# Output bias folded into the value-by-Wo product through the PE, and the second layernorm's normalise moved from VectorE to ScalarE, with the loads, semaphores and Pool steps around them

A Trainium2 kernel in raw Bass, reviewed for correctness before it was run.

## The reference

~~~python
import numpy as np
import jax
import jax.numpy as jnp
def _softmax(x, axis=-1):
    return jax.nn.softmax(x, axis=axis)
def _gelu(x):
    return jax.nn.gelu(x, approximate=True)
def _silu(x):
    return jax.nn.silu(x)
def _sigmoid(x):
    return jax.nn.sigmoid(x)
def _layernorm(x, axis=-1, eps=1e-05):
    m = jnp.mean(x, axis=axis, keepdims=True)
    v = jnp.var(x, axis=axis, keepdims=True)
    return (x - m) / jnp.sqrt(v + eps)
def _scatter_add(tgt, idx, src, axis=0):
    return tgt.at[idx].add(src)
def _segment_sum(src, seg, n):
    return jax.ops.segment_sum(src, seg, n)
kernel_name = 'mk_xattn_ffn_d1_seqx_r4_268c5f'
def setup_inputs(seed: int=0):
    np.random.seed(seed)
    _w = jnp.asarray
    def _rec_inputs():
        import jax
        import jax.numpy as jnp
        _rk = jax.random.key(seed)
        x = -0.0002928 + 1 * jax.random.normal(jax.random.fold_in(_rk, 1), (2, 1024, 256), jnp.float32)
        _lenS = 1024 - jax.random.randint(jax.random.fold_in(_rk, 7), (2,), 0, max(1, 1024 // 4) + 1, jnp.int32)
        _lenS2 = 77 - jax.random.randint(jax.random.fold_in(_rk, 8), (2,), 0, max(1, 77 // 4) + 1, jnp.int32)
        _ctx_1024P = jax.random.normal(jax.random.fold_in(_rk, 11), (2, 16, 256), jnp.float32)
        _ctx_1024c = jax.random.dirichlet(jax.random.fold_in(_rk, 511), 0.3 * jnp.ones((16,), jnp.float32), (2, 77))
        _ctx_1024t = jnp.einsum('bsk,bkd->bsd', _ctx_1024c, _ctx_1024P)
        _ctx_1024t = _ctx_1024t * jax.lax.rsqrt(jnp.mean(jnp.square(_ctx_1024t)) + 1e-12) * 0.953939
        ctx_1024 = -1.39393e-06 + 0.999914 * (_ctx_1024t + 0.3 * jax.random.normal(jax.random.fold_in(_rk, 611), (2, 77, 256), jnp.float32))
        _validS = jnp.arange(1024)[None, :] < _lenS[:, None]
        _validS2 = jnp.arange(77)[None, :] < _lenS2[:, None]
        _causal = jnp.tril(jnp.ones((1024, 1024), dtype=bool))
        mask_BxSxS2_bk1 = jnp.broadcast_to(_validS2[:, None, :], (2, 1024, 77))
        return (x, ctx_1024, mask_BxSxS2_bk1)
    x, ctx_1024, mask_BxSxS2_bk1 = _rec_inputs()
    def _L0_xattn_setup():
        import jax, jax.numpy as jnp
        import numpy as np
        DIM = 256
        HEADS = 16
        DIM_HEAD = 64
        INNER = HEADS * DIM_HEAD
        B, N = (2, 512)
        key = jax.random.key(seed)
        ks = jax.random.split(key, 8)
        q = jax.random.normal(ks[0], (B, N, DIM), dtype=jnp.float32)
        k = jax.random.normal(ks[1], (B, N, DIM), dtype=jnp.float32)
        v = jax.random.normal(ks[2], (B, N, DIM), dtype=jnp.float32)
        causal = jnp.triu(jnp.ones((N, N), dtype=jnp.bool_), k=1)
        mask = jnp.broadcast_to(causal, (B, N, N))
        s = 0.02
        Wq = jax.random.normal(ks[3], (DIM, INNER), dtype=jnp.float32) * s
        Wk = jax.random.normal(ks[4], (DIM, INNER), dtype=jnp.float32) * s
        Wv = jax.random.normal(ks[5], (DIM, INNER), dtype=jnp.float32) * s
        Wo = jax.random.normal(ks[6], (INNER, DIM), dtype=jnp.float32) * s
        bo = jnp.zeros((DIM,), dtype=jnp.float32)
        return {'q': q, 'k': k, 'v': v, 'mask': mask, 'Wq': Wq, 'Wk': Wk, 'Wv': Wv, 'Wo': Wo, 'bo': bo}
    _L0_xattn_all = _L0_xattn_setup()
    _L0_xattn_in = {k: v for k, v in _L0_xattn_all.items() if k in ('Wq', 'Wk', 'Wv', 'Wo', 'bo')}
    del _L0_xattn_all
    def _L0_ffn_setup():
        import jax, jax.numpy as jnp
        import numpy as np
        TOP_K = 2
        ROUTE_SCALE = 1.0
        EPS = 1e-20
        key = jax.random.key(seed)
        ks = jax.random.split(key, 8)
        dim, hid, E, X = (256, 704, 8, 1)
        std = 0.02
        x = jax.random.normal(ks[0], (2, 512, dim), dtype=jnp.float32)
        w1 = jax.random.normal(ks[1], (E, hid, dim), dtype=jnp.float32) * std
        w2 = jax.random.normal(ks[2], (E, dim, hid), dtype=jnp.float32) * std
        w3 = jax.random.normal(ks[3], (E, hid, dim), dtype=jnp.float32) * std
        new_w1 = jax.random.normal(ks[4], (X, hid, dim), dtype=jnp.float32) * std
        new_w2 = jnp.zeros((X, dim, hid), dtype=jnp.float32)
        new_w3 = jax.random.normal(ks[5], (X, hid, dim), dtype=jnp.float32) * std
        gate_weight = jax.random.normal(ks[6], (E, dim), dtype=jnp.float32) * std
        new_gate_weight = jax.random.normal(ks[7], (X, dim), dtype=jnp.float32) * std
        gate_bias = jnp.zeros((X,), dtype=jnp.float32)
        return dict(x=x, w1=w1, w2=w2, w3=w3, new_w1=new_w1, new_w2=new_w2, new_w3=new_w3, gate_weight=gate_weight, new_gate_weight=new_gate_weight, gate_bias=gate_bias)
    _L0_ffn_all = _L0_ffn_setup()
    _L0_ffn_in = {k: v for k, v in _L0_ffn_all.items() if k in ('w1', 'w2', 'w3', 'new_w1', 'new_w2', 'new_w3', 'gate_weight', 'new_gate_weight', 'gate_bias')}
    del _L0_ffn_all
    return {'x': x, 'ctx_1024': ctx_1024, 'mask_BxSxS2_bk1': mask_BxSxS2_bk1, 'L0_xattn_Wq': _L0_xattn_in['Wq'], 'L0_xattn_Wk': _L0_xattn_in['Wk'], 'L0_xattn_Wv': _L0_xattn_in['Wv'], 'L0_xattn_Wo': _L0_xattn_in['Wo'], 'L0_xattn_bo': _L0_xattn_in['bo'], 'L0_ffn_w1': _L0_ffn_in['w1'], 'L0_ffn_w2': _L0_ffn_in['w2'], 'L0_ffn_w3': _L0_ffn_in['w3'], 'L0_ffn_new_w1': _L0_ffn_in['new_w1'], 'L0_ffn_new_w2': _L0_ffn_in['new_w2'], 'L0_ffn_new_w3': _L0_ffn_in['new_w3'], 'L0_ffn_gate_weight': _L0_ffn_in['gate_weight'], 'L0_ffn_new_gate_weight': _L0_ffn_in['new_gate_weight'], 'L0_ffn_gate_bias': _L0_ffn_in['gate_bias']}
def reference(x, ctx_1024, mask_BxSxS2_bk1, L0_xattn_Wq, L0_xattn_Wk, L0_xattn_Wv, L0_xattn_Wo, L0_xattn_bo, L0_ffn_w1, L0_ffn_w2, L0_ffn_w3, L0_ffn_new_w1, L0_ffn_new_w2, L0_ffn_new_w3, L0_ffn_gate_weight, L0_ffn_new_gate_weight, L0_ffn_gate_bias):
    import jax
    import jax.numpy as jnp
    def _L0_xattn_ref(q, k, v, mask, Wq, Wk, Wv, Wo, bo):
        import jax, jax.numpy as jnp
        import numpy as np
        DIM = 256
        HEADS = 16
        DIM_HEAD = 64
        INNER = HEADS * DIM_HEAD
        B, N = (2, 512)
        h, d = (HEADS, DIM_HEAD)
        scale = d ** (-0.5)
        b, n, _ = q.shape
        def heads_split(x):
            return x.reshape(b, -1, h, d).transpose(0, 2, 1, 3)
        qh = heads_split(q @ Wq)
        kh = heads_split(k @ Wk)
        vh = heads_split(v @ Wv)
        dots = jnp.einsum('bhid,bhjd->bhij', qh, kh) * scale
        mask_value = -jnp.finfo(dots.dtype).max
        dots = jnp.where(mask[:, None, :, :], mask_value, dots)
        attn = jax.nn.softmax(dots, axis=-1)
        out = jnp.einsum('bhij,bhjd->bhid', attn, vh)
        out = out.transpose(0, 2, 1, 3).reshape(b, n, h * d)
        out = out @ Wo + bo
        return out
    def _L0_ffn_ref(x, w1, w2, w3, new_w1, new_w2, new_w3, gate_weight, new_gate_weight, gate_bias):
        import jax, jax.numpy as jnp
        import numpy as np
        TOP_K = 2
        ROUTE_SCALE = 1.0
        EPS = 1e-20
        bs, slen, dim = x.shape
        x_flat = x.reshape(-1, dim)
        ew1 = jnp.concatenate([w1, new_w1], axis=0)
        ew2 = jnp.concatenate([w2, new_w2], axis=0)
        ew3 = jnp.concatenate([w3, new_w3], axis=0)
        gate = jnp.concatenate([gate_weight, new_gate_weight], axis=0)
        e_orig = w1.shape[0]
        e_tot = gate.shape[0]
        bias = jnp.concatenate([jnp.zeros((e_orig,), x.dtype), gate_bias])
        scores = jax.nn.sigmoid((x_flat @ gate.T + bias).astype(jnp.float32))
        top_scores, selected = jax.lax.top_k(scores, TOP_K)
        top_scores = top_scores / (jnp.sum(top_scores, axis=-1, keepdims=True) + EPS)
        top_scores = top_scores * ROUTE_SCALE
        onehot = jax.nn.one_hot(selected, e_tot, dtype=jnp.float32)
        cw = jnp.einsum('tk,tke->te', top_scores, onehot)
        out = jnp.zeros_like(x_flat)
        for e in range(e_tot):
            h = jax.nn.silu(x_flat @ ew1[e].T) * (x_flat @ ew3[e].T)
            out = out + cw[:, e:e + 1] * (h @ ew2[e].T)
        return out.reshape(bs, slen, dim)
    x = x + _L0_xattn_ref(_layernorm(x, axis=-1), ctx_1024, ctx_1024, mask_BxSxS2_bk1, L0_xattn_Wq, L0_xattn_Wk, L0_xattn_Wv, L0_xattn_Wo, L0_xattn_bo)
    x = x + _L0_ffn_ref(_layernorm(x, axis=-1), L0_ffn_w1, L0_ffn_w2, L0_ffn_w3, L0_ffn_new_w1, L0_ffn_new_w2, L0_ffn_new_w3, L0_ffn_gate_weight, L0_ffn_new_gate_weight, L0_ffn_gate_bias)
    return x
_drawn_inputs = setup_inputs
def setup_inputs(seed=0):
    import zlib
    import numpy as np
    out = dict(_drawn_inputs(seed))
    spreads = {'L0_xattn_bo': (0.0, 0.1), 'L0_ffn_new_w2': (0.0, 0.273)}
    factors = {'L0_xattn_Wq': 6.908,
     'L0_xattn_Wk': 6.908,
     'L0_ffn_w1': 2.95,
     'L0_ffn_w2': 2.789,
     'L0_ffn_w3': 2.767}
    for name, (base, spread) in spreads.items():
        noise = np.random.default_rng([zlib.crc32(name.encode()), seed]).standard_normal(out[name].shape)
        drawn = base * np.exp(spread * noise) if base else spread * noise
        out[name] = jnp.asarray(drawn.astype(out[name].dtype))
    for name, factor in factors.items():
        out[name] = (out[name] * factor).astype(out[name].dtype)
    return out
~~~

## The kernel before

This version passed the check below.

Parts that the change does not touch are left out, as marked.

~~~python
from contextlib import ExitStack
import itertools
import numpy as np
import concourse.bass as bass
from concourse import mybir
F32, F16, BF16 = mybir.dt.float32, mybir.dt.float16, mybir.dt.bfloat16
I32, U32, U8 = mybir.dt.int32, mybir.dt.uint32, mybir.dt.uint8
ALU = mybir.AluOpType
ACT = mybir.ActivationFunctionType
AX = mybir.AxisListType
P = 128
B, N, D = 2, 1024, 256
T = B * N
J = 77
HEADS, DH = 16, 64
INNER = HEADS * DH
HJ = HEADS * J
HJP = 1280
NCH = HJP // P
PAIRS = HEADS // 2
PJ = 2 * J
KD = D // P
E9 = 9
HID = 704
HC = 6
HB = 2 * HID // P
HCUT = HID // P * P
NT = T // P
TPB = NT // B
NF = (2 * T - E9) // P + E9
TR = T + 2 * P
W13C = KD * 2 * HID
WC = W13C + HC * D
EARLY = 7
SLOTS = 3
# ... lines 36 to 38 left out
FAR = 65536.0
QC = WC // 4
SC_H = [6, 6, 4]
LN_EPS = 1e-5
SP_P, SP_B, SP_W = 1024.0, 64.0, 64.0
MASKED = -3.0e38
Z_ONE = 16.635532
C_ID, C_TRI, C_IOTA, C_LT, C_TOK, C_P = 0, 128, 256, 384, 465, 481
C_ALL = 483
def at_least(eng, sem, n):
    if n > 0:
        eng.wait_ge(sem, n)
def build(nc, x, ctxT, mask, wq, wk, wv, wo, bo, wt, gate, gbias, consts, out):
    with ExitStack() as ctx:
        def sb(name, shape, dt):
            return ctx.enter_context(nc.sbuf_tensor(name, shape, dt))
        def sem(name):
            return ctx.enter_context(nc.semaphore(name))
        def sems(name, n):
            return [sem(f"{name}{k}") for k in range(n)]
        acc = out
        xn2_rows = nc.dram_tensor("xn2_rows", [TR, D], F32, kind="Internal").ap()
        w_all = sb("w_all", [P, E9 * 2 * WC], F16)
        con = sb("con", [P, C_ALL], F32)
        idb = sb("idb", [P, P], BF16)
        trib = sb("trib", [P, P], BF16)
        onesb = sb("onesb", [P, P], BF16)
        iota16 = sb("iota16", [P, P], F16)
        bo_b = sb("bo_b", [P, D], F32)
        gb_b = sb("gb_b", [P, E9], F32)
        gate_sb = sb("gate_sb", [P, KD, E9], F32)
        mv_all = sb("mv_all", [P, NT, 2], F32)
        rstd_all = sb("rstd_all", [P, NT], F32)
        nmr_all = sb("nmr_all", [P, NT], F32)
        st_all = sb("st_all", [P, 4, 6], F32)
        mhalf = sb("mhalf", [P, NT], F32)
        eps = sb("eps", [P, 1], F32)
        lg = sb("lg", [P, NT, E9], F32)
        idx_all = sb("idx_all", [P, NF], U32)
        cw_all = sb("cw_all", [P, NF], F32)
        eid = sb("eid", [P, NF], I32)
        stage = sb("stage", [P, SLOTS, QC], F32)
        WORK = 37328
        work = sb("work", [P, WORK], mybir.dt.uint8)
        ps = ctx.enter_context(nc.psum_tensor("ps", [P, 8, 512], F32))
        def view(base, off, shape, dt):
            n = int(np.prod(shape)) * mybir.dt.size(dt)
# ... lines 86 to 90 left out
        LATE = EARLY * 2 * WC
        late = w_all[:, LATE:]
        def lview(off, shape, dt):
            n = int(np.prod(shape)) * mybir.dt.size(dt)
# ... lines 95 to 124 left out
        ROUTE = o
        xbuf, o = view(work, o, [2, D], F32)
        xnb, o = view(work, o, [2, D], F32)
        ROUTE_MID = o
        ebuf0, o = view(work, o, [HJP], F32)
        ROUTE_END = o
# ... lines 131 to 185 left out
        R = {}
# ... lines 187 to 195 left out
        ]:
            if name == "sel":
                assert o <= ROUTE_MID, (o, ROUTE_MID)
            if name == "slot":
                R["ecmp"], _ = view(work, o, [NF2, E9], F32)
            if name == "u1":
                R["ueq2"], o2 = view(work, o, [2, NT, NF2], F16)
            R[name], o = view(work, o, shape, dt)
            o = (o + 3) // 4 * 4
        assert max(o, o2) <= ROUTE_END, (o, o2, ROUTE_END)
        con_in, bc_in, ctx_in, mask_in = (sem(n) for n in ("con_in", "bc_in", "ctx_in", "mask_in"))
        wk_in, wq_in, wv_in = sems("wk_in", 2), sems("wq_in", 4), sems("wv_in", 2)
        wo_in, xall_in, half_mm = sems("wo_in", 2), sems("xall_in", 3), sem("half_mm")
        setup = sem("setup")
        cpy = sem("cpy")
        mask_ok = sem("mask_ok")
        stats1, stat1_ok, rstd1 = sem("stats1"), sem("stat1_ok"), sem("rstd1")
        vz_ok, kv_mm, k_ok = (sem(n) for n in ("vz_ok", "kv_mm", "k_ok"))
        v_half = sems("v_half", 2)
        a_mm, a_hi_ok, a_lo_ok = sem("a_mm"), sem("a_hi_ok"), sem("a_lo_ok")
        b_mm, b_hi_ok, b_lo_ok = sem("b_mm"), sem("b_hi_ok"), sem("b_lo_ok")
        w_in = sems("w_in", SLOTS)
        w_sc_ok, w_hi_ok, w_lo_ok = sem("w_sc_ok"), sem("w_hi_ok"), sem("w_lo_ok")
        x_in, xr_in = sems("x_in", 2), sems("xr_in", 2)
        x1_out, xn2_out, xn2_late = sems("x1_out", 2), sems("xn2_out", 2), sems("xn2_late", 2)
        xn_ok, xt_mm, xh_ok, xl_ok, sc_mm = (sem(n) for n in ("xn_ok", "xt_mm", "xh_ok", "xl_ok", "sc_mm"))
        max_ok, sub_ok, exp_ok, sum_ok, rec_ok, norm_ok = (sem(n) for n in (
            "max_ok", "sub_ok", "exp_ok", "sum_ok", "rec_ok", "norm_ok"))
        pt_mm, ph_ok, pl_ok, out_mm, xb_ok, x1_ok = (sem(n) for n in ("pt_mm", "ph_ok", "pl_ok", "out_mm", "xb_ok", "x1_ok"))
        st_ok, mv_ok, ve_ok, rstd_ok, xn2_ok = (sem(n) for n in ("st_ok", "mv_ok", "ve_ok", "rstd_ok", "xn2_ok"))
        xn2t_mm, xn2t_ok, gate_mm, lg_ok = (sem(n) for n in ("xn2t_mm", "xn2t_ok", "gate_mm", "lg_ok"))
        rt = sem("rt")
        cut_ok, max8_ok = sem("cut_ok"), sem("max8_ok")
        x0_mm, x0h_ok, x0l_ok = sem("x0_mm"), sem("x0h_ok"), sem("x0l_ok")
        s16_ok, rank_mm, top_ok, sig_ok, v1_ok, u1_ok, v2_ok, map_mm, idx_ok, eid_ok, tab_ok, held_ok = (sem(n) for n in (
            "s16_ok", "rank_mm", "top_ok", "sig_ok", "v1_ok", "u1_ok", "v2_ok", "map_mm", "idx_ok", "eid_ok", "tab_ok", "held_ok"))
        zero_ok, zero_out, clear = sem("zero_ok"), sem("zero_out"), sem("clear")
        g_in, s_out = sems("g_in", 2), sems("s_out", 2)
        fxh_ok, fxl_ok, w13_mm, silu_ok, h_ok = (sem(n) for n in (
            "fxh_ok", "fxl_ok", "w13_mm", "silu_ok", "h_ok"))
        hh_ok, hl_ok, w2_mm, y_ok = (sem(n) for n in ("hh_ok", "hl_ok", "w2_mm", "y_ok"))
        xt_in, ht_in = sems("xt_in", 2), sems("ht_in", 2)
        xv = x.rearrange("(i p) d -> i p d", p=P)
        LAG_OUT, LAG_X1, LAG_XN2, LAG_G = 2, 3, 4, 5
        W_STEP = 2
        W_PRE = 4
        WARM, WARM_IDS, WARM_OUT = 40, 30, 16
        def on(s, lag):
            return 0 <= s - lag < NT
        def cap(n):
            return min(n, NT)
        F_FIRST, F_LAST = -3, NF + 5
        Y_BANKS = (7, 4)
# ... lines 249 to 254 left out
        W_LAST = W_STEP + 2 * EARLY - W_PRE // 2
# ... lines 256 to 263 left out
        def w_chunk(c, plane):
            q = w_place(c)
            off = (q // 4) * 2 * WC + plane * WC + (q % 4) * QC
            return w_all[:, off:off + QC]
        def stored(eng, i):
            if i < 0:
                return
# ... lines 271 to 276 left out
        def chunk_heads(c, r):
            base = r * PAIRS * J
            lo, hi = max(c * P - base, 0), min((c + 1) * P - base, PAIRS * J)
            return range(lo // J, (hi - 1) // J + 1) if lo < hi else range(0)
        def b_bank(k):
            return ps[:, B_BANKS[k], :].rearrange("p (b d) -> p b d", b=B)
        K_BANKS, A_BANKS, V_BANKS = (4, 5, 6, 7), (0, 1, 2, 3), (4, 5, 6)
        B_CHUNKS, B_BANKS = (0, 5, 1, 6, 2, 8, 3, 7, 4, 9), (3, 4, 5, 6, 3, 4, 3, 4, 5, 6)
        RANK_BANK, ID_BANK, CW_BANK, X0_BANK = (0, 5), (1, 6), 5, 4
        WARM_BANK, WARM_LATE = 5, 2
        X_CUTS = (0, 2, 4, NT)
        S_CUTS = (0, 2, 4, 8, 12, NT)
# ... lines 289 to 297 left out
        def _(sp):
# ... lines 299 to 304 left out
            def load_x_all(g):
                i0, i1 = X_CUTS[g], X_CUTS[g + 1]
                sp.dma_start(x_all[:, i0:i1], x_tiles[:, i0:i1]).then_inc(xall_in[g], 16)
            def load_wv(g):
                sp.dma_start(wv_sb[:, :, g * half:(g + 1) * half],
                             wv[:, g * half:(g + 1) * half].rearrange("(k p) n -> p k n", p=P)).then_inc(wv_in[g], 16)
            for g in range(4):
                sp.dma_start(wq_sb[:, 2 * g:2 * g + 2],
                             wq[2 * g * P:2 * (g + 1) * P].rearrange("(m p) n -> p m n", p=P)).then_inc(wq_in[g], 16)
                if g == 0:
                    load_x_all(0)
                if g == 1:
                    sp.dma_start(con[:], consts).then_inc(con_in, 16)
                    load_wv(0)
            load_wv(1)
            sp.dma_start(mask32, mask).then_inc(mask_in, 16)
            load_x_all(1)
            for g in range(2):
                sp.dma_start(wo_sb[:, 4 * g:4 * g + 4],
                             wo[g * half:(g + 1) * half].rearrange("(m p) n -> p m n", p=P)).then_inc(wo_in[g], 16)
            def load_w(c):
                at_least(sp, w_lo_ok, c - SLOTS + 1)
                q = w_place(c)
                sp.dma_start(stage[:, c % SLOTS, :], wt[q // 4, :, q % 4 * QC:(q % 4 + 1) * QC]).then_inc(w_in[c % SLOTS], 16)
            for c in range(W_PRE - 1):
                load_w(c)
            load_x_all(2)
            sp.wait_ge(zero_ok, 1)
            zero = xn2t.rearrange("p k t -> p (k t)")
            for rows in (slice(T, T + P), slice(T + P, TR)):
                sp.dma_start(acc[rows, :], zero).then_inc(zero_out, 16)
                sp.dma_start(xn2_rows[rows, :], zero).then_inc(zero_out, 16)
            sp.dma_start(bo_b[:], bo.partition_broadcast(P)).then_inc(bc_in, 16)
            sp.dma_start(gb_b[:], gbias.partition_broadcast(P)).then_inc(bc_in, 16)
            sp.dma_start(gate_sb[:], gate.rearrange("(k p) e -> p k e", p=P)).then_inc(bc_in, 16)
            def load_x(i):
                at_least(sp, xn_ok, i - 1)
                sp.dma_start(xbuf[:, i % 2], xv[i]).then_inc(x_in[i % 2], 16)
            def load_xr(i):
                at_least(sp, x1_ok, i - 1)
                sp.dma_start(xrb[:, i % 2], xv[i]).then_inc(xr_in[i % 2], 16)
            def store_x1(i):
                sp.wait_ge(x1_ok, i + 1)
                sp.dma_start(acc[i * P:(i + 1) * P, :], x1b[:, i % 2]).then_inc(x1_out[i % 2], 16)
            def store_xn2(i):
                sp.wait_ge(xn2_ok, i + 1)
                landed = xn2_out[i % 2] if i < K1 else xn2_late[i % 2]
                sp.dma_start(xn2_rows[i * P:(i + 1) * P, :], xn2b[:, i % 2]).then_inc(landed, 16)
            def step(n):
                if on(n, -2) and n >= 0:
                    load_x(n + 2)
                if on(n, LAG_X1 + 1):
                    store_x1(n - LAG_X1 - 1)
                if on(n, LAG_G):
# ... lines 359 to 412 left out
        def _(pe):
# ... lines 414 to 418 left out
            def key_side(m):
                pe.wait_ge(k_ok, PAIRS if m >= 2 else m + 1)
                pe.wait_ge(wq_in[m // 2], 16)
                at_least(pe, a_lo_ok, 2 * m - 2)
# ... lines 423 to 435 left out
            def b_terms(k, r):
                return [(k, r, b, m) for b in range(B) for m in chunk_heads(B_CHUNKS[k], r)]
            def b_product(k, r, b, m, start=False, stop=False):
                rows, cols = slice(r * DH, (r + 1) * DH), slice(B_CHUNKS[k] * P, (B_CHUNKS[k] + 1) * P)
                return pe.matmul(b_bank(k)[:, b], vz[rows, m % 3, b, cols], wo_sb[rows, m, :], start=start, stop=stop,
                                 skip_group_check=True)
            def make_b(g):
                at_least(pe, b_lo_ok, (0, 0, 2, 6, 6)[g])
                for half in range(2):
                    pe.wait_ge(wo_in[half], 16)
                    pe.wait_ge(v_half[half], PAIRS)
                even, odd = b_terms(2 * g, 0), b_terms(2 * g + 1, 1)
                rest = b_terms(2 * g, 1)
                assert len(even) == len(odd)
                for i in range(len(even)):
                    end = i == len(even) - 1
                    mm = b_product(*even[i], start=(i == 0), stop=(end and not rest))
                    if end:
                        mm.then_inc(half_mm if rest else b_mm, 1)
                    mm = b_product(*odd[i], start=(i == 0), stop=end)
                    if end:
                        mm.then_inc(b_mm, 1)
                if rest:
                    pe.wait_ge(half_mm, 1)
                    for i in range(len(rest)):
                        mm = b_product(*rest[i], stop=(i == len(rest) - 1))
                    mm.then_inc(b_mm, 1)
            def warm(n, bank):
                for _ in range(n):
                    pe.matmul(ps[:, bank, 0:P], onesb[:], onesb[:], start=True, stop=True)
            pe.wait_ge(cpy, 1)
            warm(WARM, WARM_BANK)
            pe.wait_ge(ctx_in, 16)
            for m in range(PAIRS):
                pe.wait_ge(wk_in[m // (PAIRS // 2)], 16)
                at_least(pe, k_ok, m - 3)
                head_values(wk_sb, m, K_BANKS[m % 4])
            def norm_turn(i):
# ... lines 474 to 476 left out
                for k in range(KD):
                    mm = pe.transpose(ps[:, 7, k * P:(k + 1) * P], xnb[:, i % 2, k * P:(k + 1) * P], con[:, C_ID:C_ID + P])
                mm.then_inc(xt_mm, 1)
            def scores(i):
# ... lines 481 to 518 left out
            def gate_turn(i):
                pe.wait_ge(xn2_ok, i + 1)
                at_least(pe, lg_ok, i)
                pe.wait_ge(xl_ok, cap(i + LAG_G + 2))
                pe.wait_ge(xh_ok, cap(i + LAG_G + 2))
                for k in range(KD):
                    mm = pe.transpose(ps[:, 7, k * P:(k + 1) * P], xn2b[:, i % 2, k * P:(k + 1) * P], con[:, C_ID:C_ID + P])
                mm.then_inc(xn2t_mm, 1)
            def gate_logits(i):
                pe.wait_ge(xn2t_ok, i + 1)
# ... lines 529 to 564 left out
            def step(n):
# ... lines 566 to 582 left out
                if n == LAG_G:
                    pe.wait_ge(bc_in, 48)
                if n == NT - 1:
                    gate_logits(n - LAG_G)
# ... lines 587 to 666 left out
            def expert(t):
                pe.wait_ge(eid_ok, 1 if t < NF1 else 2)
                return pe.value_load(eid[0:1, t:t + 1], min_val=0, max_val=E9 - 1)
            eids = {0: expert(0)}
# ... lines 671 to 694 left out
        def _(act):
# ... lines 696 to 709 left out
            def b_high(g):
                act.wait_ge(b_mm, 2 * g + 2)
                for k in (2 * g, 2 * g + 1):
                    act.activation(b_hi[:, :, B_CHUNKS[k], :], b_bank(k), ACT.Copy, scale=SP_B).then_inc(b_hi_ok, 1)
            def normalise(i):
                at_least(act, x_in[i % 2], (i // 2) * 16)
                at_least(act, xt_mm, i - 1)
                act.wait_ge(rstd1, 4 * sum(i >= c for c in S_CUTS[:-1]))
                src = x_all[:, i] if i < 2 else xbuf[:, i % 2]
                act.activation(xnb[:, i % 2], src, ACT.Identity, bias=nmr_all[:, i:i + 1],
                               scale=rstd_all[:, i:i + 1]).then_inc(xn_ok, 1)
            def w_high(c):
                act.wait_ge(w_in[c % SLOTS], c // SLOTS * 16 + 16)
                act.activation(stage[:, c % SLOTS, :], stage[:, c % SLOTS, :], ACT.Copy, scale=SP_W).then_inc(w_sc_ok, 1)
                act.wait_ge(w_sc_ok, c + 1)
                act.activation(w_chunk(c, 0), stage[:, c % SLOTS, :], ACT.Copy).then_inc(w_hi_ok, 1)
            def w_direct(c):
                act.wait_ge(w_in[c % SLOTS], c // SLOTS * 16 + 16)
                act.activation(w_chunk(c, 0), stage[:, c % SLOTS, :], ACT.Copy, scale=SP_W).then_inc(w_hi_ok, 1)
            def x_high(i):
                act.wait_ge(xt_mm, i + 1)
                at_least(act, sc_mm, 3 * (i - 1))
                act.activation(x_h[:, i % 2], ps[:, 7, 0:D].rearrange("p (k t) -> p k t", k=KD), ACT.Copy).then_inc(xh_ok, 1)
            def exp(i):
                act.wait_ge(sub_ok, 3 * i + 3)
                act.activation(ebuf[i % 2][:, 0:HJ], ebuf[i % 2][:, 0:HJ], ACT.Exp, scale=DH ** -0.5).then_inc(exp_ok, 1)
            def p_high(i):
                at_least(act, out_mm, i)
                for g, (c0, c1) in enumerate(((0, 4), (4, 8), (8, 10))):
                    act.wait_ge(pt_mm, 3 * i + g + 1)
                    act.activation(pt_h[:, c0:c1, :], ps[:, 3 + g, 0:(c1 - c0) * P].rearrange("p (c t) -> p c t", t=P),
                                   ACT.Copy, scale=SP_P).then_inc(ph_ok, 1)
            def gate_copy(i):
                act.wait_ge(xn2t_mm, i + 1)
                at_least(act, gate_mm, i)
                act.activation(xn2t, ps[:, 7, 0:D].rearrange("p (k t) -> p k t", k=KD), ACT.Copy).then_inc(xn2t_ok, 1)
# ... lines 746 to 748 left out
            def step(n):
# ... lines 750 to 759 left out
                if n == 1:
                    w_high(2)
                    x_high(2)
                    normalise(3)
                    w_high(W_PRE - 1)
                    exp(1)
                    b_high(3)
                    b_high(4)
                    return
                if on(n, LAG_OUT):
                    p_high(n - LAG_OUT)
                if on(n, -1):
                    x_high(n + 1)
                if n == W_STEP:
                    act.wait_ge(b_mm, NCH)
                if n == W_STEP + (4 * EARLY - 4 - W_PRE) // 2:
                    act.wait_ge(stat1_ok, len(S_CUTS) - 1)
                if n == NT - 1:
                    gate_copy(n - LAG_G)
                if on_w(n):
                    w_high(w_at(n))
                    w_high(w_at(n) + 1)
                if n == LAG_G:
                    act.wait_ge(zero_out, 64)
                if on(n, LAG_G) and n != NT - 1:
                    gate_copy(n - LAG_G)
                if on(n, -2):
                    normalise(n + 2)
                if on(n, 0):
                    exp(n)
            def first_high():
# ... lines 791 to 826 left out
            def silu(t):
                at_least(act, hl_ok, t - 1)
                for c in range(2):
                    act.wait_ge(w13_mm, 4 * t + c + 1)
                    act.activation(sg[:, t % 2, c * HID // 2:(c + 1) * HID // 2], ps[:, c, 0:HID // 2], ACT.Silu,
                                   scale=1.0 / SP_W).then_inc(silu_ok, 1)
            def h_high(t):
                at_least(act, ht_in[t % 2], (t // 2) * 16)
                act.wait_ge(h_ok, 2 * t + 2)
                act.activation(hs[:, t % 2, 0:HID], sg[:, t % 2], ACT.Copy).then_inc(hh_ok, 1)
            def weigh(t):
                act.wait_ge(w2_mm, t + 1)
                at_least(act, s_out[t % 2], (t // 2) * 16)
                act.activation(yb[:, t % 2], ps[:, Y_BANKS[t % 2], 0:D], ACT.Copy, scale=cw_all[:, t:t + 1]).then_inc(y_ok, 1)
            def fstep(n):
                if onf(n, 1):
# ... lines 843 to 876 left out
        def _(dve):
# ... lines 878 to 888 left out
            def b_low(g):
                for k in (2 * g, 2 * g + 1):
                    c = B_CHUNKS[k]
                    dve.wait_ge(b_hi_ok, k + 1)
                    dve.scalar_tensor_tensor(out=b_lo[:, :, c, :], in0=b_bank(k), scalar=SP_B, in1=b_hi[:, :, c, :],
                                             op0=ALU.mult, op1=ALU.subtract).then_inc(b_lo_ok, 1)
            def stats1_of(i0, i1):
                for i in range(i0, i1):
# ... lines 897 to 902 left out
            def a_low(m):
                for h in (2 * m, 2 * m + 1):
# ... lines 905 to 907 left out
                    dve.tensor_tensor(a_lo[:, :, :, cols], src, a_hi[:, :, :, cols], ALU.subtract).then_inc(a_lo_ok, 1)
            dve.wait_ge(xall_in[0], 16)
            stats1_of(0, 2)
            aggregate1(0)
# ... lines 912 to 931 left out
            def sums(i):
                dve.wait_ge(exp_ok, i + 1)
                dve.tensor_reduce(rs[:, i % 2], ebuf[i % 2][:, 0:HJ].rearrange("p (h j) -> p h j", j=J), AX.X,
                                  ALU.add).then_inc(sum_ok, 1)
                dve.wait_ge(sum_ok, i + 1)
                at_least(dve, norm_ok, i - 1)
                dve.reciprocal(rr[:, i % 2], rs[:, i % 2]).then_inc(rec_ok, 1)
            def p_low(i):
                for g, (c0, c1) in enumerate(((0, 4), (4, 8), (8, 10))):
                    dve.wait_ge(ph_ok, 3 * i + g + 1)
                    dve.scalar_tensor_tensor(out=pt_l[:, c0:c1, :],
                                             in0=ps[:, 3 + g, 0:(c1 - c0) * P].rearrange("p (c t) -> p c t", t=P),
                                             scalar=SP_P, in1=pt_h[:, c0:c1, :], op0=ALU.mult,
                                             op1=ALU.subtract).then_inc(pl_ok, 1)
            def residual(i):
                dve.wait_ge(out_mm, i + 1)
                dve.wait_ge(xb_ok, i + 1)
                at_least(dve, x1_out[i % 2], (i // 2) * 16)
                at_least(dve, xn2_ok, i - 1)
                dve.scalar_tensor_tensor(out=x1b[:, i % 2], in0=ps[:, 6, 0:D], scalar=1.0 / (SP_P * SP_B),
                                         in1=xrb[:, i % 2], op0=ALU.mult, op1=ALU.add).then_inc(x1_ok, 1)
            def stats(i):
                dve.wait_ge(x1_ok, i + 1)
                dve.bn_stats(st6[:, i % 2], x1b[:, i % 2]).then_inc(st_ok, 1)
            def aggregate(i):
                dve.wait_ge(st_ok, i + 1)
                at_least(dve, xn2_ok, i - 1)
                at_least(dve, rstd_ok, i - 1)
                dve.bn_aggr(mv2[:, i % 2], st6[:, i % 2]).then_inc(mv_ok, 1)
            def normalise2(i):
                dve.wait_ge(rstd_ok, i + 1)
                stored(dve, i - 2)
                at_least(dve, xn2t_mm, i - 1)
                dve.tensor_scalar(xn2b[:, i % 2], x1b[:, i % 2], mv2[:, i % 2, 0:1], rstd2[:, i % 2], ALU.subtract,
                                  ALU.mult).then_inc(xn2_ok, 1)
            def logits(i):
                dve.wait_ge(gate_mm, i + 1)
                dve.tensor_tensor(lg[:, i, :], ps[:, 7, D:D + E9], gb_b[:], ALU.add).then_inc(lg_ok, 1)
            def pick(i):
                val, idx = top_val[:, 2 * i:2 * i + 8], top_idx[:, 2 * i:2 * i + 8]
                dve.wait_ge(lg_ok, i + 1)
                dve.tensor_scalar(lg[:, i, :], lg[:, i, :], Z_ONE, None, ALU.min).then_inc(cut_ok, 1)
                dve.wait_ge(cut_ok, i + 1)
                at_least(dve, top_ok, i)
# ... lines 976 to 978 left out
            def w_rest(c):
                dve.wait_ge(w_lo_ok, c)
                dve.wait_ge(w_hi_ok, c + 1)
                dve.scalar_tensor_tensor(out=w_chunk(c, 1), in0=stage[:, c % SLOTS, :], scalar=SP_W, in1=w_chunk(c, 0),
                                         op0=ALU.mult, op1=ALU.subtract).then_inc(w_lo_ok, 1)
            count = [0]
            def link(ins):
                count[0] += 1
                ins.then_inc(rt, 1)
                dve.wait_ge(rt, count[0])
            r = R
            lt = con[:, C_LT:C_LT + E9 * E9].rearrange("p (a b) -> p a b", b=E9)
            def by_expert(a, n):
                return a.unsqueeze(1).to_broadcast([P, n, E9])
            def experts_of(ph):
# ... lines 994 to 1001 left out
                link(ins)
                dve.tensor_tensor(s16[:, 0:hi, :], r["oh"][:, 0, 0:hi], r["oh"][:, 1, 0:hi], ALU.add).then_inc(s16_ok, 1)
            def tiles_of(total):
                link(total)
# ... lines 1006 to 1046 left out
            def rows_of(ph):
                lo, n = (0, NF1) if ph == 0 else (NF1, NF2)
                tab = map_of(ph)
                dve.wait_ge(map_mm, 1 if ph == 0 else 3)
                for odd in range(2):
                    ins = dve.tensor_scalar(r["pad"][:, odd:n:2], tab[0][:, odd:n:2], 0.0, con[:, C_P + odd:C_P + odd + 1],
                                            ALU.is_equal, ALU.mult)
                link(ins)
                dve.scalar_tensor_tensor(out=idx_all[:, lo:lo + n], in0=tab[0], scalar=float(T), in1=r["pad"][:, 0:n],
                                         op0=ALU.add, op1=ALU.add).then_inc(idx_ok, 1)
                link(dve.tensor_tensor(r["ecmp"][:, 0:n], con[:, C_IOTA:C_IOTA + n].unsqueeze(2).to_broadcast([P, n, E9]),
                                       by_expert(r["cin"], n), ALU.is_ge))
                link(dve.tensor_reduce(r["ef"][:, 0:n], r["ecmp"][:, 0:n], AX.X, ALU.add))
                dve.tensor_scalar(eid[:, lo:lo + n], r["ef"][:, 0:n], float(E9 - 1), None, ALU.min).then_inc(eid_ok, 1)
            def held_of(ph):
                lo, n = (0, NF1) if ph == 0 else (NF1, NF2)
                dve.wait_ge(eid_ok, ph + 1)
                link(dve.tensor_tensor(r["ef"][:, 0:n - 1], eid[:, lo + 1:lo + n], eid[:, lo:lo + n - 1], ALU.not_equal))
                dve.tensor_scalar(held[:, lo + 1:lo + n], r["ef"][:, 0:n - 1], 16.0, None, ALU.mult).then_inc(held_ok, 1)
            def shares():
                v1, v2 = r["val"][:, 0], r["val"][:, 1]
# ... lines 1068 to 1074 left out
            def tile_weights(ph):
                lo, n = (0, NF1) if ph == 0 else (NF1, NF2)
                tab = map_of(ph)
                dve.wait_ge(map_mm, 2 if ph == 0 else 3)
                link(dve.tensor_copy(r["cws"][:, 0:n], tab[1]))
                link(dve.tensor_tensor(r["cws"][:, 0:n], tab[2], r["cws"][:, 0:n], ALU.add))
                dve.tensor_scalar(cw_all[:, lo:lo + n], r["cws"][:, 0:n], 1.0 / SP_W, None, ALU.mult).then_inc(tab_ok, 1)
            def second_counts():
                rank = rank_of(1)
# ... lines 1084 to 1100 left out
            def step(n):
                if on(n, 1):
                    sums(n - 1)
                if n == 1:
                    b_low(1)
                    b_low(2)
                    dve.wait_ge(xall_in[2], 16)
                    stats1_of(4, 6)
                if n == 2:
                    b_low(4)
                if on(n, LAG_OUT):
                    p_low(n - LAG_OUT)
                if on(n, -1) and n not in (0, 1):
                    x_low(n + 1)
                if on(n, LAG_X1):
                    residual(n - LAG_X1)
                if on(n, 0):
                    maxima(n)
                if on(n, LAG_X1):
                    stats(n - LAG_X1)
                if on(n, 0):
                    shift(n)
                if on(n, LAG_X1):
                    aggregate(n - LAG_X1)
                if n in (0, 1):
                    x_low(n + 1)
                if on(n, LAG_XN2):
                    normalise2(n - LAG_XN2)
                if n == 0:
                    b_low(0)
                if n == 1:
                    stats1_of(6, 8)
                    aggregate1(2)
                    b_low(3)
                    dve.wait_ge(bc_in, 48)
                for g in (3, 4):
                    if n in (4 * g - 9, 4 * g - 8):
                        stats1_of(4 * g + 2 * (n - 4 * g + 9) - 4, 4 * g + 2 * (n - 4 * g + 9) - 2)
                    if n == 4 * g - 8:
                        aggregate1(g)
                if on(n, LAG_G):
                    logits(n - LAG_G)
                    pick(n - LAG_G)
# ... lines 1144 to 1190 left out
            for m in (6, 7):
                v_odd(m)
            dve.wait_ge(xall_in[1], 16)
            stats1_of(2, 4)
            aggregate1(1)
# ... lines 1196 to 1205 left out
            def hidden(t):
                for c in range(2):
# ... lines 1208 to 1210 left out
                    dve.scalar_tensor_tensor(out=sg[:, t % 2, cols], in0=ps[:, 2 + c, 0:HID // 2], scalar=1.0 / SP_W,
                                             in1=sg[:, t % 2, cols], op0=ALU.mult, op1=ALU.mult).then_inc(h_ok, 1)
            def h_low(t):
                dve.wait_ge(hh_ok, t + 1)
# ... lines 1215 to 1270 left out
        def _(pool):
            def rstd_first(g):
                i = slice(*S_CUTS[g:g + 2])
                pool.wait_ge(stat1_ok, g + 1)
                pool.tensor_scalar(rstd_all[:, i], mv_all[:, i, 1], LN_EPS, None, ALU.add).then_inc(rstd1, 1)
                pool.tensor_scalar(nmr_all[:, i], mv_all[:, i, 0], -1.0, None, ALU.mult).then_inc(rstd1, 1)
                pool.wait_ge(rstd1, 4 * g + 2)
                pool.tensor_tensor(rstd_all[:, i], rstd_all[:, i], mhalf[:, i], ALU.pow).then_inc(rstd1, 1)
                pool.wait_ge(rstd1, 4 * g + 3)
                pool.tensor_tensor(nmr_all[:, i], nmr_all[:, i], rstd_all[:, i], ALU.mult).then_inc(rstd1, 1)
            pool.memset(vz, 0.0).then_inc(vz_ok, 1)
            pool.wait_ge(con_in, 16)
            pool.tensor_copy(idb[:], con[:, C_ID:C_ID + P])
            pool.tensor_copy(trib[:], con[:, C_TRI:C_TRI + P])
            pool.tensor_copy(iota16[:], con[:, C_IOTA:C_IOTA + P]).then_inc(setup, 1)
            pool.wait_ge(cpy, 1)
            rstd_first(0)
            pool.wait_ge(mask_in, 16)
            pool.tensor_scalar(maskb, mask8, MASKED, None, ALU.mult).then_inc(mask_ok, 1)
            rstd_first(1)
            def w_low(c):
                pool.wait_ge(w_hi_ok, c + 1)
                pool.tensor_tensor(w_chunk(c, 1), stage[:, c % SLOTS, :], w_chunk(c, 0), ALU.subtract).then_inc(w_lo_ok, 1)
            def norm(i):
                pool.wait_ge(rec_ok, i + 1)
                e3 = ebuf[i % 2][:, 0:HJ].rearrange("p (h j) -> p h j", j=J)
                pool.tensor_tensor(e3, e3, rr[:, i % 2].unsqueeze(2).to_broadcast([P, HEADS, J]), ALU.mult).then_inc(norm_ok, 1)
            def bias(i):
                pool.wait_ge(xr_in[i % 2], (i // 2) * 16 + 16)
                pool.tensor_tensor(xrb[:, i % 2], xrb[:, i % 2], bo_b[:], ALU.add).then_inc(xb_ok, 1)
            def rstd(i):
                pool.wait_ge(mv_ok, i + 1)
                pool.tensor_tensor(ve2[:, i % 2], mv2[:, i % 2, 1:2], eps[:], ALU.add).then_inc(ve_ok, 1)
                pool.wait_ge(ve_ok, i + 1)
                pool.tensor_tensor(rstd2[:, i % 2], ve2[:, i % 2], mhalf[:, 0:1], ALU.pow).then_inc(rstd_ok, 1)
            def step(n):
                if n == 2:
                    pool.wait_ge(bc_in, 48)
                if on(n, 2):
                    bias(n - 2)
                if on_w(n - 1):
                    w_low(w_at(n - 1) + 1)
                if n == 0:
                    w_low(0)
                    w_low(1)
                if on(n, 1):
                    norm(n - 1)
                if n == 1:
                    w_low(2)
                    rstd_first(2)
                    w_low(W_PRE - 1)
                if n in (5, 9):
                    rstd_first(n // 4 + 2)
                if on_w(n):
                    w_low(w_at(n))
                if on(n, LAG_X1):
                    rstd(n - LAG_X1)
            for n in range(NT + 1):
                step(n)
            bias(NT - 1)
            pool.wait_ge(idx_ok, 1)
            pool.wait_ge(zero_out, 64)
            pool.wait_ge(pt_mm, 3 * NT)
            stored(pool, K1 - 2)
            stored(pool, K1 - 1)
            def gather(t):
                at_least(pool, g_in[t % 2], (t // 2) * 16)
                if t == 2:
                    pool.wait_ge(x0_mm, 1)
                at_least(pool, fxl_ok, t - 2)
                pool.indirect_dma_start(out=xg[:, t % 2], out_offset=None, in_=xn2_rows[0:K1 * P, :] if t < NF1 else xn2_rows,
                                        in_offset=bass.IndirectOffsetOnAxis(ap=idx_all[:, t:t + 1], axis=0)
                                        ).then_inc(g_in[t % 2], 16)
            def held_by(t):
                if t < 3 or t == NF1 or t >= NF:
                    return None
                pool.wait_ge(held_ok, 1 if t < NF1 else 2)
                return pool.value_load(held[0:1, t:t + 1], min_val=0, max_val=16)
            def scatter(t, more):
                landed = (t + 1) // 2 * 16
                at_least(pool, s_out[t % 2], (t // 2) * 16)
# ... lines 1352 to 1354 left out
                else:
                    pool.wait_ge(s_out[1 - t % 2], more + (landed - 16))
                    pool.sem_inc(clear, 1)
                pool.indirect_dma_start(out=acc, out_offset=bass.IndirectOffsetOnAxis(ap=idx_all[:, t:t + 1], axis=0),
                                        in_=yb[:, t % 2], in_offset=None, compute_op=ALU.add).then_inc(s_out[t % 2], 16)
            more = {}
            def fstep(n):
# ... lines 1362 to 1389 left out
def kernel(**inputs):
# ... lines 1391 to 1415 left out
    for name, v in arrays.items():
        v = np.ascontiguousarray(v)
        ins["in_" + name] = v
        args.append(nc.dram_tensor("in_" + name, v.shape, mybir.dt.from_np(v.dtype), kind="ExternalInput").ap())
    out = nc.dram_tensor("out_rows", (TR, D), F32, kind="ExternalOutput").ap()
# ... lines 1421 to 1424 left out
~~~

## The change

The change takes work off Pool and VectorE in the attention loop. The output bias `bo` is no longer added to each residual tile on Pool. It is added once to the 77 key rows of head 0 in the value-times-Wo table by an identity matmul, and since head 0's softmax weights sum to one, every token receives `bo` exactly once. The second layernorm's normalise runs on ScalarE as `Identity` with scale `rstd2` and bias `nmr2` = -mean*rstd for the tiles inside the main loop, while the last four tiles keep the VectorE form.

~~~diff
--- before.py
+++ after.py
@@ -69,8 +69,9 @@
         gate_sb = sb("gate_sb", [P, KD, E9], F32)
         mv_all = sb("mv_all", [P, NT, 2], F32)
         rstd_all = sb("rstd_all", [P, NT], F32)
         nmr_all = sb("nmr_all", [P, NT], F32)
+        nmr2 = sb("nmr2", [P, 2], F32)
         st_all = sb("st_all", [P, 4, 6], F32)
         mhalf = sb("mhalf", [P, NT], F32)
         eps = sb("eps", [P, 1], F32)
         lg = sb("lg", [P, NT, E9], F32)
@@ -204,9 +205,9 @@
             o = (o + 3) // 4 * 4
         assert max(o, o2) <= ROUTE_END, (o, o2, ROUTE_END)
         con_in, bc_in, ctx_in, mask_in = (sem(n) for n in ("con_in", "bc_in", "ctx_in", "mask_in"))
         wk_in, wq_in, wv_in = sems("wk_in", 2), sems("wq_in", 4), sems("wv_in", 2)
-        wo_in, xall_in, half_mm = sems("wo_in", 2), sems("xall_in", 3), sem("half_mm")
+        wo_in, xall_in, half_mm, bo_in = sems("wo_in", 2), sems("xall_in", 3), sem("half_mm"), sem("bo_in")
         setup = sem("setup")
         cpy = sem("cpy")
         mask_ok = sem("mask_ok")
         stats1, stat1_ok, rstd1 = sem("stats1"), sem("stat1_ok"), sem("rstd1")
@@ -223,9 +224,10 @@
             "max_ok", "sub_ok", "exp_ok", "sum_ok", "rec_ok", "norm_ok"))
         pt_mm, ph_ok, pl_ok, out_mm, xb_ok, x1_ok = (sem(n) for n in ("pt_mm", "ph_ok", "pl_ok", "out_mm", "xb_ok", "x1_ok"))
         st_ok, mv_ok, ve_ok, rstd_ok, xn2_ok = (sem(n) for n in ("st_ok", "mv_ok", "ve_ok", "rstd_ok", "xn2_ok"))
         xn2t_mm, xn2t_ok, gate_mm, lg_ok = (sem(n) for n in ("xn2t_mm", "xn2t_ok", "gate_mm", "lg_ok"))
-        rt = sem("rt")
+        rt, nm_ok, pow_ok = sem("rt"), sem("nm_ok"), sem("pow_ok")
+        N2_ACT = NT - 4
         cut_ok, max8_ok = sem("cut_ok"), sem("max8_ok")
         x0_mm, x0h_ok, x0l_ok = sem("x0_mm"), sem("x0h_ok"), sem("x0l_ok")
         s16_ok, rank_mm, top_ok, sig_ok, v1_ok, u1_ok, v2_ok, map_mm, idx_ok, eid_ok, tab_ok, held_ok = (sem(n) for n in (
             "s16_ok", "rank_mm", "top_ok", "sig_ok", "v1_ok", "u1_ok", "v2_ok", "map_mm", "idx_ok", "eid_ok", "tab_ok", "held_ok"))
@@ -318,8 +320,9 @@
                     load_wv(0)
             load_wv(1)
             sp.dma_start(mask32, mask).then_inc(mask_in, 16)
             load_x_all(1)
+            sp.dma_start(bo_b[:], bo.partition_broadcast(P)).then_inc(bo_in, 16)
             for g in range(2):
                 sp.dma_start(wo_sb[:, 4 * g:4 * g + 4],
                              wo[g * half:(g + 1) * half].rearrange("(m p) n -> p m n", p=P)).then_inc(wo_in[g], 16)
             def load_w(c):
@@ -333,9 +336,8 @@
             zero = xn2t.rearrange("p k t -> p (k t)")
             for rows in (slice(T, T + P), slice(T + P, TR)):
                 sp.dma_start(acc[rows, :], zero).then_inc(zero_out, 16)
                 sp.dma_start(xn2_rows[rows, :], zero).then_inc(zero_out, 16)
-            sp.dma_start(bo_b[:], bo.partition_broadcast(P)).then_inc(bc_in, 16)
             sp.dma_start(gb_b[:], gbias.partition_broadcast(P)).then_inc(bc_in, 16)
             sp.dma_start(gate_sb[:], gate.rearrange("(k p) e -> p k e", p=P)).then_inc(bc_in, 16)
             def load_x(i):
                 at_least(sp, xn_ok, i - 1)
@@ -444,20 +446,29 @@
                 for half in range(2):
                     pe.wait_ge(wo_in[half], 16)
                     pe.wait_ge(v_half[half], PAIRS)
                 even, odd = b_terms(2 * g, 0), b_terms(2 * g + 1, 1)
+                if g == 0:
+                    pe.wait_ge(bo_in, 16)
                 rest = b_terms(2 * g, 1)
                 assert len(even) == len(odd)
                 for i in range(len(even)):
                     end = i == len(even) - 1
-                    mm = b_product(*even[i], start=(i == 0), stop=(end and not rest))
+                    more = rest or g == 0
+                    mm = b_product(*even[i], start=(i == 0), stop=(end and not more))
                     if end:
-                        mm.then_inc(half_mm if rest else b_mm, 1)
+                        mm.then_inc(half_mm if more else b_mm, 1)
                     mm = b_product(*odd[i], start=(i == 0), stop=end)
                     if end:
                         mm.then_inc(b_mm, 1)
+                    if g == 0 and end:
+                        pe.wait_ge(half_mm, 1)
+                        for b in range(B):
+                            mm = pe.matmul(b_bank(0)[0:J, b], con[:, C_ID:C_ID + J], bo_b[:], start=False, stop=(b == B - 1),
+                                           skip_group_check=True)
+                        mm.then_inc(b_mm, 1)
                 if rest:
-                    pe.wait_ge(half_mm, 1)
+                    pe.wait_ge(half_mm, 2)
                     for i in range(len(rest)):
                         mm = b_product(*rest[i], stop=(i == len(rest) - 1))
                     mm.then_inc(b_mm, 1)
             def warm(n, bank):
@@ -729,8 +740,14 @@
             def x_high(i):
                 act.wait_ge(xt_mm, i + 1)
                 at_least(act, sc_mm, 3 * (i - 1))
                 act.activation(x_h[:, i % 2], ps[:, 7, 0:D].rearrange("p (k t) -> p k t", k=KD), ACT.Copy).then_inc(xh_ok, 1)
+            def normalise2(i):
+                act.wait_ge(rstd_ok, i + 1)
+                stored(act, i - 2)
+                at_least(act, xn2t_mm, i - 1)
+                act.activation(xn2b[:, i % 2], x1b[:, i % 2], ACT.Identity, bias=nmr2[:, i % 2:i % 2 + 1],
+                               scale=rstd2[:, i % 2]).then_inc(xn2_ok, 1)
             def exp(i):
                 act.wait_ge(sub_ok, 3 * i + 3)
                 act.activation(ebuf[i % 2][:, 0:HJ], ebuf[i % 2][:, 0:HJ], ACT.Exp, scale=DH ** -0.5).then_inc(exp_ok, 1)
             def p_high(i):
@@ -769,8 +786,10 @@
                 if on(n, LAG_OUT):
                     p_high(n - LAG_OUT)
                 if on(n, -1):
                     x_high(n + 1)
+                if on(n, LAG_XN2):
+                    normalise2(n - LAG_XN2)
                 if n == W_STEP:
                     act.wait_ge(b_mm, NCH)
                 if n == W_STEP + (4 * EARLY - 4 - W_PRE) // 2:
                     act.wait_ge(stat1_ok, len(S_CUTS) - 1)
@@ -944,9 +963,9 @@
                                              scalar=SP_P, in1=pt_h[:, c0:c1, :], op0=ALU.mult,
                                              op1=ALU.subtract).then_inc(pl_ok, 1)
             def residual(i):
                 dve.wait_ge(out_mm, i + 1)
-                dve.wait_ge(xb_ok, i + 1)
+                dve.wait_ge(xr_in[i % 2], (i // 2) * 16 + 16)
                 at_least(dve, x1_out[i % 2], (i // 2) * 16)
                 at_least(dve, xn2_ok, i - 1)
                 dve.scalar_tensor_tensor(out=x1b[:, i % 2], in0=ps[:, 6, 0:D], scalar=1.0 / (SP_P * SP_B),
                                          in1=xrb[:, i % 2], op0=ALU.mult, op1=ALU.add).then_inc(x1_ok, 1)
@@ -1123,10 +1142,8 @@
                 if on(n, LAG_X1):
                     aggregate(n - LAG_X1)
                 if n in (0, 1):
                     x_low(n + 1)
-                if on(n, LAG_XN2):
-                    normalise2(n - LAG_XN2)
                 if n == 0:
                     b_low(0)
                 if n == 1:
                     stats1_of(6, 8)
@@ -1294,21 +1311,26 @@
             def norm(i):
                 pool.wait_ge(rec_ok, i + 1)
                 e3 = ebuf[i % 2][:, 0:HJ].rearrange("p (h j) -> p h j", j=J)
                 pool.tensor_tensor(e3, e3, rr[:, i % 2].unsqueeze(2).to_broadcast([P, HEADS, J]), ALU.mult).then_inc(norm_ok, 1)
-            def bias(i):
-                pool.wait_ge(xr_in[i % 2], (i // 2) * 16 + 16)
-                pool.tensor_tensor(xrb[:, i % 2], xrb[:, i % 2], bo_b[:], ALU.add).then_inc(xb_ok, 1)
             def rstd(i):
                 pool.wait_ge(mv_ok, i + 1)
+                late = i >= N2_ACT
                 pool.tensor_tensor(ve2[:, i % 2], mv2[:, i % 2, 1:2], eps[:], ALU.add).then_inc(ve_ok, 1)
+                if not late:
+                    at_least(pool, xn2_ok, i - 1)
+                    pool.tensor_scalar(nmr2[:, i % 2:i % 2 + 1], mv2[:, i % 2, 0:1], -1.0, None, ALU.mult).then_inc(nm_ok, 1)
                 pool.wait_ge(ve_ok, i + 1)
-                pool.tensor_tensor(rstd2[:, i % 2], ve2[:, i % 2], mhalf[:, 0:1], ALU.pow).then_inc(rstd_ok, 1)
+                mm = pool.tensor_tensor(rstd2[:, i % 2], ve2[:, i % 2], mhalf[:, 0:1], ALU.pow)
+                if late:
+                    mm.then_inc(rstd_ok, 1)
+                else:
+                    mm.then_inc(pow_ok, 1)
+                    pool.wait_ge(pow_ok, i + 1)
+                    pool.wait_ge(nm_ok, i + 1)
+                    nm = nmr2[:, i % 2:i % 2 + 1]
+                    pool.tensor_tensor(nm, nm, rstd2[:, i % 2], ALU.mult).then_inc(rstd_ok, 1)
             def step(n):
-                if n == 2:
-                    pool.wait_ge(bc_in, 48)
-                if on(n, 2):
-                    bias(n - 2)
                 if on_w(n - 1):
                     w_low(w_at(n - 1) + 1)
                 if n == 0:
                     w_low(0)
@@ -1326,9 +1348,8 @@
                 if on(n, LAG_X1):
                     rstd(n - LAG_X1)
             for n in range(NT + 1):
                 step(n)
-            bias(NT - 1)
             pool.wait_ge(idx_ok, 1)
             pool.wait_ge(zero_out, 64)
             pool.wait_ge(pt_mm, 3 * NT)
             stored(pool, K1 - 2)
~~~

## The check

The check is the build for the chip, then a run in the instruction-level simulator with its race detector on. The run must end, and the outputs must be finite and agree with the reference within bounds. The ways it can end:

A. it passes
B. a data race: two accesses to the same memory (SBUF, PSUM or DRAM) that nothing orders, a PSUM bank conflict among them
C. a semaphore race: a wait that different increments can meet, or an increment or clear that is not ordered with a wait and can change what the wait sees
D. deadlock or hang: instructions wait on each other for ever, whether the build finds the cycle, the simulator stops, or the run times out
E. NaN or inf turns up in an output or on the way
F. wrong values: finite, but they differ from the reference by more than the check allows
G. a read of memory that was never written or still holds another tile's data, or an access out of bounds
H. the build refuses the kernel: no space, an operand or instruction that the hardware rules do not allow, or a check of the builder such as low-precision accumulation
I. the chip stops the program with an error

## The review, before the run

**Loads and their semaphore counts (least trust).** Before the change, three SP DMAs incremented `bc_in`: `bo_b`, `gb_b` and `gate_sb`, 16 each, 48 in all. The change moves the `bo_b` load earlier and gives it `.then_inc(bo_in, 16)`. Only `gb_b` and `gate_sb` still increment `bc_in`, so it ends at 32.

Three waits asked for 48. The Pool wait at `n == 2` is deleted along with `bias`. The other two stand outside every hunk and are unchanged: `dve.wait_ge(bc_in, 48)` in VectorE's `step` at `n == 1`, and `pe.wait_ge(bc_in, 48)` at `n == LAG_G`.

A fourth incrementer in omitted lines is unlikely. The three visible loads are exactly what the waits guard, and with 64 in total the old wait for 48 would not have proved that all had landed.

**What follows from 32 < 48.** VectorE finishes `sums(0)`, `maxima(1)`, `shift(1)`, `x_low(2)`, `stats1_of(6, 8)`, `aggregate1(2)` and `b_low(3)` in trip 1, then blocks. Trip 2 never starts there.
- `sums(1)` never runs, so Pool's `norm(1)` waits on `rec_ok` >= 2 for ever.
- `shift(2)` never runs, so ScalarE's `exp(2)` cannot see `sub_ok` >= 9.
- PE, which needs VectorE's low halves, stops within a few products, and SP stops behind the others.

**Bias matmul on bank 3.** For `g == 0`, `chunk_heads(0, 0)` gives m = 0, 1, so `even` has four terms. `odd` (chunk 5) has four as well, and `rest` is empty. The last even product increments `half_mm`, PE waits for 1, and two products with `start=False` add onto columns already written. `b_mm` still gets two increments for this group: one from `odd`, one from the bias.

Only `g == 4` has a `rest` (chunk 4, 24 rows of the second half). Its wait is correctly raised to `half_mm` >= 2.

The product `con[:, C_ID:C_ID + J]` by `bo_b` is fp32, 77 rows by 256 columns, and gives `bo` per row. The table is scaled by `SP_B` only on evacuation, so the unscaled bias is right. `bo_b` is ordered by `pe.wait_ge(bo_in, 16)`.

PE's read of `con` needs an earlier wait that covers its load, such as one reached through `con_in`. The transposes in `norm_turn` get it through `rstd1` and `xn_ok`, but whether one precedes `make_b(0)` is in omitted lines. That leaves a small chance of a race.

**Residual.** `residual` now waits on `xr_in` directly at `(i // 2) * 16 + 16`, the value Pool's `bias` used. `load_xr` still waits on `x1_ok` before overwriting `xrb`. Safe.

**ScalarE normalise.** `N2_ACT = NT - 4` = 12 matches `LAG_XN2` = 4: trips 0 to 15 cover tiles 0 to 11, and tiles 12 to 15 belong to the tail.
- For tiles 0 to 11, `nmr2` and `rstd2` are overwritten only after `at_least(pool, xn2_ok, i - 1)`, so tile i-2 has been read.
- `pow_ok` and `nm_ok` get one increment per early tile, against waits of i+1.
- `rstd_ok` gets one increment per tile and follows the read of `mv2`, so `aggregate` is ordered.
- `xn2b` reuse keeps `stored` and `xn2t_mm`. ScalarE reads `x1b` after `rstd_ok`, and `residual` overwrites it after `xn2_ok`.

**Numerics.** x*rstd - mean*rstd in fp32 is the form the first layernorm already uses. Head 0's weights sum to one within rounding, so the bias is kept.

**Space.** `nmr2` is 8 bytes per partition, which is negligible.

The dataflow looks sound. The unchanged thresholds on `bc_in` do not.

Chances: A 3%, B 2%, C 1%, D 91%, E 0.5%, F 1%, G 0.5%, H 1%, I 0%.

Forecast: D

## The result

The version deadlocked.

~~~text
DeadlockException: Deadlock detected!
simulate(): machine quiescent with 18 timeline(s) still parked — deadlock:
  core 0 I-11591: parked on SemWait { wait: SyncWait { sync_type: semaphore, id: 163, ant_name: Some("pt_mm"), wait_mode: sem_ge_imm, wait_value: Some(3), wait_reg: None }, receive_overhead_ns: 8 }
  core 0 I-11593: parked on DeviceAcquire { device: Engine { engine: Activation, component: WAIT_STAGE }, role: OTHER, parts: DeviceParts { mask: 65535, mode: 0 } }
  core 0 I-12715: parked on SemWait { wait: SyncWait { sync_type: semaphore, id: 101, ant_name: Some("bc_in"), wait_mode: sem_ge_imm, wait_value: Some(48), wait_reg: None }, receive_overhead_ns: 11 }
  core 0 I-14116: parked on SemWait { wait: SyncWait { sync_type: semaphore, id: 161, ant_name: Some("rec_ok"), wait_mode: sem_ge_imm, wait_value: Some(2), wait_reg: None }, receive_overhead_ns: 35 }
  core 0 I-14118: parked on DeviceAcquire { device: Engine { engine: Pool, component: WAIT_STAGE }, role: OTHER, parts: DeviceParts { mask: 65535, mode: 0 } }
  core 0 I-14120: parked on DeviceAcquire { device: Engine { engine: Pool, component: WAIT_STAGE }, role: OTHER, parts: DeviceParts { mask: 65535, mode: 0 } }
  core 0 I-14122: parked on DeviceAcquire { device: Engine { engine: Pool, component: WAIT_STAGE }, role: OTHER, parts: DeviceParts { mask: 65535, mode: 0 } }
  core 0 I-14124: parked on DeviceAcquire { device: Engine { engine: Pool, component: WAIT_STAGE }, role: OTHER, parts: DeviceParts { mask: 65535, mode: 0 } }
  core 0 I-14126: parked on DeviceAcquire { device: Engine { engine: Pool, component: WAIT_STAGE }, role: OTHER, parts: DeviceParts { mask: 65535, mode: 0 } }
  core 0 I-14127: parked on DeviceAcquire { device: Engine { engine: Pool, component: WAIT_STAGE }, role: OTHER, parts: DeviceParts { mask: 65535, mode: 0 } }
  core 0 I-14129: parked on DeviceAcquire { device: Engine { engine: Pool, component: WAIT_STAGE }, role: OTHER, parts: DeviceParts { mask: 65535, mode: 0 } }
  core 0 I-14131: parked on DeviceAcquire { device: Engine { engine: Pool, component: WAIT_STAGE }, role: OTHER, parts: DeviceParts { mask: 65535, mode: 0 } }
  core 0 I-818: parked on DeviceAcquire { device: Engine { engine: PE, component: WAIT_STAGE }, role: OTHER, parts: DeviceParts { mask: 65535, mode: 0 } }
  core 0 I-818: parked on SemWait { wait: SyncWait { sync_type: semaphore, id: 135, ant_name: Some("b_lo_ok"), wait_mode: sem_ge_imm, wait_value: Some(9), wait_reg: None }, receive_overhead_ns: 29 }
[cut]
~~~

## The repair

A later version passed the same check. Against the failing version:

~~~diff
--- before.py
+++ after.py
@@ -586,19 +586,19 @@
                     for g in range(3 * n, 3 + 2 * n):
                         make_b(g)
                 elif on(n, -1):
                     norm_turn(n + 1)
                 if n == LAG_OUT:
                     pe.wait_ge(b_lo_ok, NCH)
                 if on(n, 0) and n not in (0, 1):
                     scores(n)
                 if n == LAG_G:
-                    pe.wait_ge(bc_in, 48)
+                    pe.wait_ge(bc_in, 32)
                 if n == NT - 1:
                     gate_logits(n - LAG_G)
                 elif on(n, LAG_G):
                     gate_turn(n - LAG_G)
                 if on(n, LAG_OUT):
                     project(n - LAG_OUT)
                 if on(n, LAG_G) and n != NT - 1:
                     gate_logits(n - LAG_G)
             def first_turn():
@@ -1143,19 +1143,19 @@
                     aggregate(n - LAG_X1)
                 if n in (0, 1):
                     x_low(n + 1)
                 if n == 0:
                     b_low(0)
                 if n == 1:
                     stats1_of(6, 8)
                     aggregate1(2)
                     b_low(3)
-                    dve.wait_ge(bc_in, 48)
+                    dve.wait_ge(bc_in, 32)
                 for g in (3, 4):
                     if n in (4 * g - 9, 4 * g - 8):
                         stats1_of(4 * g + 2 * (n - 4 * g + 9) - 4, 4 * g + 2 * (n - 4 * g + 9) - 2)
                     if n == 4 * g - 8:
                         aggregate1(g)
                 if on(n, LAG_G):
                     logits(n - LAG_G)
                     pick(n - LAG_G)
             def first_low():
~~~

## Which parts matter

Each of these was run through the same check:

- only the part of the repair at lines 595 to 595 (from `pe.wait_ge(bc_in, 48)`) of the failing version: deadlocked, as before
- only the part of the repair at lines 1152 to 1152 (from `dve.wait_ge(bc_in, 48)`) of the failing version: deadlocked, as before

## Why

**The fault.** The change moved the `bo_b` load and gave it its own semaphore, `.then_inc(bo_in, 16)`, but left two waits at the old total of `bc_in`. Three loads used to add 16 each, making 48. Only `gb_b` and `gate_sb` still add to `bc_in`, so it ends at 32. The waits `dve.wait_ge(bc_in, 48)` and `pe.wait_ge(bc_in, 48)` stand outside every hunk of the change. No circular wait is needed: the increment that the waits count on no longer exists.

**How the message comes about, in code order.**

- VectorE, `step(1)`: the branch `if n == 1:` calls `b_low(3)` and then waits for 48. This fits the parked wait on `bc_in`.
- VectorE, `step(2)`: `sums(1)` and `b_low(4)` come after that wait and never run.
- `b_low` adds two to `b_lo_ok` per call. `b_low(0)` runs in trip 0, and `b_low(1)`, `b_low(2)` and `b_low(3)` run in trip 1 before the wait. The visible calls therefore leave `b_lo_ok` at 8. The ninth increment belongs to `b_low(4)`, and PE is parked on `b_lo_ok` at 9.
- The PE line with that 9 is left out above. `B_BANKS[8]` is 5, and `p_high` reads its third group from bank 3 + 2 = 5. The likely reading is that PE waits for this bank before the third group of tile 0's transposes.
- ScalarE, trip 2: `p_high(0)` waits in turn for `pt_mm` at 1, 2 and 3. It is parked on 3, the increment that the stopped PE has not made.
- Pool, trip 2: `norm(1)` waits for `rec_ok` at 2. `sums(1)`, behind VectorE's wait, would make that increment.

PE, ScalarE and Pool are thus all held up behind the one VectorE wait. PE's own wait on `bc_in` stands at `n == LAG_G`, trip 5, and is not reached in this run.

**The repair.** Both thresholds become 32, the full total of the two remaining loads. This is a cure and not a silencing, because reaching 32 requires every increment from both DMAs. VectorE's later `logits` reads `gb_b`, so its data is covered. The gate logits on PE are covered by the PE wait in the same way. Neither wait needs to cover `bo_b` any longer. Its visible reader after the change is the matmul in `make_b(0)`, which waits for `bo_in` at 16.

The runs of parts decide that both lines are needed. With only the PE line at 32, VectorE still waits for 48 in trip 1. With only the VectorE line at 32, the run still deadlocked. By the code, PE then stops at its own wait for 48 in trip 5, though the message of that run is not shown.

**What has nothing to do with it.** The passing version keeps all of the following:

- the bias matmul and the raised `half_mm` wait;
- `nmr2`, `pow_ok` and `nm_ok`;
- the normalise on ScalarE;
- the `xr_in` wait in `residual`;
- the removal of Pool's `bias`.

**Not settled.** The list of parked timelines is cut, and the PE line waiting for 9 is not printed.

## On a chip

A chip would hang too: with only two loads adding 16 each, `bc_in` cannot reach 48, so VectorE would stop for good. This rests on the count in the code and on the Trainium skill, "Debugging Trainium Hangs", which names unsatisfiable semaphore waits as a cause of kernel hangs. It was not run on a chip.

## The review in hindsight

The review named the cause and the letter. The deciding step was to recount the producers of `bc_in` after one was moved away (`gb_b` and `gate_sb`, "so it ends at 32") and then to look outside the hunks for every wait on that name. It also closed the escape that a left-out line might add the missing 16: with 64 in total, the old wait for 48 would not have proved that all the loads had landed.

Its account of the consequences was partly confirmed. Pool did park on `rec_ok` at 2. One step, true in itself, does not mark where ScalarE stopped: "ScalarE's `exp(2)` cannot see `sub_ok` >= 9". ScalarE never got that far. In its `step`, `p_high(n - LAG_OUT)` comes before `exp(n)`, and the message shows it parked on `pt_mm` at 3, which is `p_high(0)` in trip 2.

Counting `b_low` calls before the VectorE wait, eight increments in all, would also have shown that the ninth and tenth entries of `B_CHUNKS` (chunks 4 and 9) never get their low halves. That would have said more exactly where PE stops than "within a few products".

The doubt about a race on `con` came to nothing in this check: the passing version keeps that matmul unchanged.

## What to carry to other kernels

When a DMA or instruction is moved to another semaphore, recount the old semaphore's total and search every engine's code for waits on it, including lines that the change does not touch. Here two engines held the stale value, and correcting either one alone still deadlocked. A wait on one semaphore, meant to prove that all of its loads, in flight together, have landed, must equal the sum of the increments that remain, 16 for each DMA in this kernel.
